# A change to a kernel

A Trainium2 kernel in raw Bass. Each change is traced through the code before it is run; then its result is given, and at the end why.

## The inputs

From the reference program:

~~~python
kernel_name = 'mk_conv_seq_d4_conv_nchw128_73e15d'
~~~

The reference program's inputs, by name, type and shape:

~~~text
x: float32 [4, 128, 64, 64]
L0_conv_gn_w: float32 [128]
L0_conv_gn_b: float32 [128]
L0_conv_qkv_w: float32 [384, 128]
L0_conv_qkv_b: float32 [384]
L0_conv_proj_w: float32 [128, 128]
L0_conv_proj_b: float32 [128]
L1_conv_bias0: float32 [128]
L1_conv_w: float32 [128, 128, 3, 3]
L1_conv_gamma: float32 [128]
L1_conv_beta: float32 [128]
L1_conv_bias1: float32 [128]
L1_conv_alpha: float32 [128]
L1_conv_bias2: float32 [128]
L2_conv_ln_g: float32 [128]
L2_conv_ln_b: float32 [128]
L2_conv_W_in: float32 [128, 512]
L2_conv_b_in: float32 [512]
L2_conv_conv_w: float32 [256, 4]
L2_conv_conv_b: float32 [256]
L2_conv_W_x: float32 [256, 40]
L2_conv_dt_w: float32 [8, 256]
L2_conv_dt_b: float32 [256]
L2_conv_A_log: float32 [256, 16]
L2_conv_D: float32 [256]
L2_conv_W_out: float32 [256, 128]
L2_conv_b_out: float32 [128]
L3_conv_qkv_w: float32 [384, 128]
L3_conv_o1_w: float32 [128, 128]
L3_conv_o2_w: float32 [128, 128]
L3_conv_kln_w: float32 [8, 1, 16]
L3_conv_kln_b: float32 [8, 1, 16]
L3_conv_vln_w: float32 [8, 1, 16]
L3_conv_vln_b: float32 [8, 1, 16]
~~~

## The kernel

This version passes the check below. Parts that the changes do not touch are left out, as marked.

~~~python
from contextlib import ExitStack, contextmanager
import concourse.bass as bass
from concourse import mybir
F32 = mybir.dt.float32
F16 = mybir.dt.float16
BF16 = mybir.dt.bfloat16
ALU = mybir.AluOpType
ACT = mybir.ActivationFunctionType
AX = mybir.AxisListType
B, C, H, W = 4, 128, 64, 64
HW = H * W
N = B * HW
CH = 512
CPB = HW // CH
class Tally:
    def __init__(self, primed=0):
        self.n = primed
        self.loops = []
    def value(self, ahead=0):
        v = self.n + ahead
        for term in self.loops:
            v = term + v
        return v
    def next(self, ahead=0):
        self.n += 1
        return self.value(ahead)
@contextmanager
def counted_loop(eng, count, *tallies):
    before = [t.n for t, _ in tallies]
    with eng.Fori(0, count) as i:
        for t, k in tallies:
            t.loops.append(i * k)
        yield i
        for (t, k), n in zip(tallies, before):
            assert t.n - n == k, (t.n - n, k)
    for (t, k), n in zip(tallies, before):
        t.loops.pop()
        t.n = n + count * k
class Chain:
    def __init__(self, eng, sem):
        self.eng, self.sem, self.done = eng, sem, Tally()
    def step(self, ins):
        ins.then_inc(self.sem, 1)
        self.eng.wait_ge(self.sem, self.done.next())
GROUPS = 8
HEADS = 4
HD = C // HEADS
ET = HW // 128
PAIRS = ET // 2
DT = CH // 128
ABLK = DT * CPB
QBOUND = 4096.0
MROW = 32768.0
def setup_attention(nc, d, X, t):
    with ExitStack() as ctx:
        sem = lambda n: ctx.enter_context(nc.semaphore(n))
        sb = lambda n, s, dt=F32: ctx.enter_context(nc.sbuf_tensor(n, s, dt))
# ... lines 58 to 85 left out
        def _(dve):
            ch = Chain(dve, dve_step)
            for b in range(B):
                dve.wait_ge(x_in[b], 16)
                for k in range(CPB):
                    nc.vector.bn_stats(stats[:, b, k, :], X[:, b * HW + k * CH: b * HW + (k + 1) * CH]).then_inc(dve_step, 1)
                    ch.done.n += 1
                dve.wait_ge(dve_step, ch.done.value())
# ... lines 94 to 110 left out
            for b in range(B):
                xb = X[:, b * HW:(b + 1) * HW]
                nc.vector.tensor_scalar(xb, xb, grp[:, 6, b:b + 1], grp[:, 7, b:b + 1], ALU.mult, ALU.add).then_inc(dve_step, 1)
# ... lines 114 to 126 left out
            ch.step(nc.vector.tensor_copy(row[:], ps[0:1, 16:272]))
            ch.step(nc.vector.tensor_reduce(top[:, 0:1], row[:], AX.X, ALU.max))
            ch.step(nc.vector.tensor_scalar(top[:, 1:2], top[:, 0:1], 1e-3, 1.0 / QBOUND, ALU.max, ALU.mult))
            assert ch.done.n == V_TOP, ch.done.n
            dve.wait_ge(pe_step, 5)
# ... lines 132 to 138 stand in the diff
        @block.tensor
        def _(pe):
            pe.wait_ge(const_in, 16 * len(loads))
            pe.wait_ge(dve_step, V_STAT)
            nc.tensor.matmul(ps[:, 0:B], group_avg[:], cst[:, :, 0], start=True, stop=True).then_inc(pe_step, 1)
# ... lines 144 to 150 left out
            nc.tensor.matmul(ps[0:1, 144:272], bnd[:, 3:4], t.ident[:], start=True, stop=True).then_inc(pe_step, 1)
            pe.wait_ge(dve_step, V_TOP)
            nc.tensor.matmul(ps[:, 300:301], ones_row[:], top[:, 1:2], start=True, stop=True).then_inc(pe_step, 1)
            pe.wait_ge(dve_step, V_TOP + 1)
            nc.tensor.matmul(ps[:, 304:305], t.proj_w[:], vec[:, 2:3], start=True, stop=True).then_inc(pe_step, 1)
V_STAT = B * (CPB + 1)
V_DEV = V_STAT + 4
V_VAR = V_DEV + 1
# ... lines 159 to 164 stand in the diff
        sb = lambda n, s, dt=F32: ctx.enter_context(nc.sbuf_tensor(n, s, dt))
        pst = lambda n, s: ctx.enter_context(nc.psum_tensor(n, s, F32))
# ... lines 167 to 257 stand in the diff
                dve.wait_ge(m_step, ms.next())
                nc.vector.tensor_scalar(MC[:, :, 0], M4[:], -1.0 / MROW, None, ALU.mult).then_inc(m_step, 1)
                dve.wait_ge(m_step, ms.next())
                nc.vector.scalar_tensor_tensor(MC[:, :, 1], M4[:], -1.0 / MROW, MC[:, :, 0], ALU.mult, ALU.subtract).then_inc(m_cols, 1)
# ... lines 262 to 365 stand in the diff
                    m = nc.tensor.matmul(M[96:98, k * 128:(k + 1) * 128], MC[:, k, :], t.ident16[:], start=True, stop=True)
                m.then_inc(m_rows, 1)
            def pair_scores(h, c, j, i):
                if i == 0:
                    pe.wait_ge(exp_done, exf.next())
                e = 2 * j + i
# ... lines 372 to 408 stand in the diff
                        pe.wait_ge(xb_ready, xb.next())
                    for j in range(PAIRS):
                        share = [at[j][k * len(at[j]) // 3:(k + 1) * len(at[j]) // 3] for k in range(3)]
                        if len(at[j]) == 2:
# ... lines 413 to 461 stand in the diff
def binary_conv(nc, d, X):
    with ExitStack() as ctx:
        sem = lambda n: ctx.enter_context(nc.semaphore(n))
        sb = lambda n, s, dt=F32: ctx.enter_context(nc.sbuf_tensor(n, s, dt))
# ... lines 466 to 473 left out
        S = ctx.enter_context(nc.psum_tensor("conv_ps", [128, CPB, CH], F32))
        l1_in, edges, signed, wsigned = sem("l1_in"), sem("edges"), sem("signed"), sem("wsigned")
        cv_mm, cv_out, cv_stat, dve_step, act_step, relu_done, l1_done = (sem(n) for n in
# ... lines 477 to 489 left out
        def _(pe):
            pe.wait_ge(edges, 4)
            pe.wait_ge(wsigned, 1)
            for b in range(B):
                pe.wait_ge(signed, b + 1)
                for k in range(CPB):
                    if b > 0:
                        pe.wait_ge(cv_out, (b - 1) * CPB + k + 1)
# ... lines 498 to 503 left out
        def _(act):
            act.wait_ge(l1_in, 48)
            nc.scalar.activation(ws[:].rearrange("p a b -> p (a b)"), wt[:], ACT.Sign).then_inc(wsigned, 1)
            for b in range(B):
                nc.scalar.activation(XS[:, b, 1:H + 1, 1:W + 1], X[:, b * HW:(b + 1) * HW].rearrange("p (h w) -> p h w", h=H),
                                     ACT.Sign, bias=vec[:, 0:1]).then_inc(signed, 1)
# ... lines 510 to 514 left out
            for b in range(B):
                act.wait_ge(relu_done, 2 * b + 2)
                xb = X[:, b * HW:(b + 1) * HW]
                nc.scalar.activation(xb, xb, ACT.Identity, bias=v[:, 9:10]).then_inc(act_step, 1)
        @block.vector
        def _(dve):
# ... lines 521 to 539 left out
            for b in range(B + 1):
                if b < B:
                    xb = X[:, b * HW:(b + 1) * HW]
# ... lines 543 to 547 left out
                if b >= 1:
                    xb = X[:, (b - 1) * HW:b * HW]
# ... lines 550 to 554 left out
NW = W // WS
# ... lines 556 to 558 left out
NS = 16
SG = 2
GR = NS // SG
DTR = 8
# ... lines 563 to 566 left out
def mamba(nc, d, X):
    with ExitStack() as ctx:
        sem = lambda n: ctx.enter_context(nc.semaphore("l2_" + n))
        sb = lambda n, s, dt=F32: ctx.enter_context(nc.sbuf_tensor("l2_" + n, s, dt))
# ... lines 571 to 574 left out
        ident, avg, ones = sb("ident", [128, 128]), sb("avg", [128, 128]), sb("ones", [128, 128])
        Am = sb("A", [128, DH * NS])
        vec = sb("vec", [128, 22])
        with ExitStack() as c1:
            sb1 = lambda n, s, dt=F32: c1.enter_context(nc.sbuf_tensor("l2_" + n, s, dt))
# ... lines 580 to 603 left out
            def _(dve):
# ... lines 605 to 615 left out
                for h in range(DH):
                    ch.step(nc.vector.tensor_tensor(taps[:, h], w_in[:, h * 128:(h + 1) * 128].unsqueeze(1).to_broadcast([128, KC, 128]),
                                                    ps[:, h, :].rearrange("p (k c) -> p k c", k=KC), ALU.mult))
                    for t in range(KC):
                        before = vec[:, 2 + h:3 + h] if t == 0 else conv_bias[:, h, t - 1:t]
# ... lines 621 to 627 left out
        XC, ZS = sb("xc", [128, 2, DH, CH]), sb("z_silu", [128, 2, DH, CH])
# ... lines 629 to 636 left out
        PB, PC, PY, PF = pst("b_rows", [128, SG, CH]), pst("c_rows_ps", [128, SG, CH]), pst("y_acc", [128, DH, CH]), pst("front", [128, 2, CH])
# ... lines 638 to 640 left out
        var_ln, cv_mm, xc_done, z_mm, zs_done, bc_mm, bc_copied, split, dp_mm = (sem(n) for n in
            ("var_ln", "cv_mm", "xc_done", "z_mm", "zs_done", "bc_mm", "bc_copied", "split", "dp_mm"))
        abs_done, relu_done, exp_done, plus_done, ln_done, delta, dtx_done = (sem(n) for n in
            ("abs_done", "relu_done", "exp_done", "plus_done", "ln_done", "delta", "dtx_done"))
# ... lines 645 to 654 left out
        cols = lambda n: bass.ds(n * CH, CH)
# ... lines 656 to 730 left out
            def chunk(i, q, back, more):
                for g in range(GR):
                    if g == 2 and back:
                        project_out()
                    if g >= 2:
                        accumulate(g - 2)
                    elif back:
                        accumulate(GR - 2 + g)
                    if g < GR - 1:
                        if g != 5 or not more:
                            b_rows(g + 1, q)
                        c_rows(g + 1, q)
                    elif more:
                        spl.n += 5
                        pe.wait_ge(split, spl.value())
                        b_rows(0, 1 - q)
                        c_rows(0, 1 - q)
                    if more:
                        if g == 3 and back:
                            pe.wait_ge(ot_done, ad.next())
                        front(i + 1, 1 - q, g, q)
                state["first"] = False
                if not more:
                    ad.n += 1
# ... lines 755 to 815 left out
            def chunk(i, q, back, more):
                dlt.n += 3
                act.wait_ge(delta, dlt.value())
                decays(q, 0)
                for g in range(GR):
                    act.wait_ge(cb_mm, cbm.next())
                    act.wait_ge(hc_done, hcf.next())
                    nc.scalar.copy(CB[:, g % 2], PC[:]).then_inc(cb_done, 1)
                    if more and g == 5:
                        front(i + 1, 1 - q, 4)
                    if g < GR - 1:
                        decays(q, g + 1)
                    if g == 2 and back:
                        act.wait_ge(op_mm, opm.next())
                        nc.scalar.activation(windows(OT[:]), by_window(PF[:, 0, :]), ACT.Identity, bias=vec[:, 1:2]).then_inc(ot_done, 1)
                    if more and g < GR - 1 and g != 4:
                        front(i + 1, 1 - q, g)
                    if more and g == GR - 2:
                        front(i + 1, 1 - q, g + 1)
# ... lines 835 to 906 left out
            def chunk(i, q, back, more):
                dtxd.n += 1
                dve.wait_ge(dtx_done, dtxd.value())
                for g in range(GR):
                    dve.wait_ge(bb_mm, bbm.next())
                    dve.wait_ge(hc_done, hcf.next())
                    nc.vector.tensor_tensor(HB[:, g % 2], PB[:].unsqueeze(1).to_broadcast([128, DH, SG, CH]),
                                            DTX[:, q].unsqueeze(2).to_broadcast([128, DH, SG, CH]), ALU.mult).then_inc(b_done, 1)
                    if g == 3 and back:
                        residual(i - 1)
                    if more and 1 <= g < GR - 1:
                        front(i + 1, 1 - q, g - 1)
                    if g == GR - 1 and more:
                        front(i + 1, 1 - q, g)
                    dve.wait_ge(b_done, bd.next())
                    dve.wait_ge(da_done, da.next())
                    flat = lambda ap: ap.rearrange("p h k t -> p (h k t)")
                    nc.vector.tensor_tensor_scan(flat(HB[:, g % 2]), flat(DA[:, g % 2]), flat(HB[:, g % 2]), 0.0, ALU.mult, ALU.add).then_inc(scanned, 1)
                    if g == 1 and back:
                        gate(1 - q)
                    if more and g == GR - 2:
                        front(i + 1, 1 - q, g)
# ... lines 929 to 939 left out
            def chunk(i, q, back, more):
                for g in range(GR):
                    pool.wait_ge(scanned, scn.next())
                    pool.wait_ge(cb_done, cbd.next())
                    pool.wait_ge(acc_mm, accf.next())
                    nc.gpsimd.tensor_tensor(HC[:, g % 2], HB[:, g % 2], CB[:, g % 2].unsqueeze(1).to_broadcast([128, DH, SG, CH]), ALU.mult).then_inc(hc_done, 1)
                    hcd.n += 1
                    if g in PAIRED:
                        pool.wait_ge(hc_done, hcd.value())
                        nc.gpsimd.tensor_tensor(HC[:, g % 2, :, 0, :], HC[:, g % 2, :, 0, :], HC[:, g % 2, :, 1, :], ALU.add).then_inc(paired, 1)
# ... lines 950 to 952 left out
TILES = CH // 128
def linear_attention(nc, d, X, out):
    with ExitStack() as ctx:
        sem = lambda n: ctx.enter_context(nc.semaphore(n))
        sb = lambda n, s, dt=F32: ctx.enter_context(nc.sbuf_tensor(n, s, dt))
        kvw, qw, o1, o2, mask, ident = sb("kv_w", [128, 256]), sb("q_w3", [128, 128]), sb("o1_w", [128, 128]), sb("o2_w", [128, 128]), sb("kv_mask", [128, 128]), sb("ident3", [128, 128])
# ... lines 959 to 961 left out
        with ExitStack() as c1:
            sb1 = lambda n, s, dt=F32: c1.enter_context(nc.sbuf_tensor(n, s, dt))
            XB = sb1("x_batch3", [128, HW])
            SQ, KV = sb1("kv_sq", [128, 2, TILES * 256]), sb1("kv_norm", [128, 3, TILES * 256])
            st = sb1("kv_std", [128, 2, TILES * 16])
# ... lines 967 to 971 left out
            xb_ready, kv_mm, sq_done, ss_done, std_done, std_step, scaled, shifted, acc_mm, kvm_done, ai_mm, ai_done, g_mm, g_done, w_step = (
# ... lines 973 to 982 left out
            def _(pe):
                xb, sc, sh, gd, kd, ad = Tally(), Tally(), Tally(), Tally(), Tally(), Tally()
# ... lines 985 to 1068 left out
        U, R, O = sb("gelu_in", [128, 2, CH]), sb("mlp_sum", [128, 2, CH]), sb("out_tile", [128, 4, CH])
        PU, PO = ctx.enter_context(nc.psum_tensor("u_ps", [128, 2, CH], F32)), ctx.enter_context(nc.psum_tensor("o_ps", [128, 2, CH], F32))
        u_mm, u_done, o_mm, r_done, out_done = (sem("mlp_" + n) for n in ("u_mm", "u_done", "o_mm", "r_done", "out_done"))
        stored = [sem(f"mlp_stored{i}") for i in range(4)]
# ... lines 1073 to 1075 left out
        def _(pe):
            for n in range(NC + 1):
                if n < NC:
                    if n >= 2:
                        pe.wait_ge(u_done, n - 1)
                    nc.tensor.matmul(PU[:, n % 2, :], G[:, n // CPB, :], X[:, n * CH:(n + 1) * CH], start=True, stop=True).then_inc(u_mm, 1)
# ... lines 1082 to 1087 left out
        def _(act):
            for n in range(NC + 2):
# ... lines 1090 to 1094 left out
                if n >= 2:
# ... lines 1096 to 1099 left out
                    nc.scalar.activation(O[:, k % 4, :], R[:, k % 2, :], ACT.Gelu).then_inc(out_done, 1)
        @block.vector
        def _(dve):
            for n in range(NC):
# ... lines 1104 to 1106 left out
                nc.vector.tensor_tensor(R[:, n % 2, :], PO[:, n % 2, :], X[:, n * CH:(n + 1) * CH], ALU.add).then_inc(r_done, 1)
        @block.sync
        def _(sp):
            for n in range(NC):
                sp.wait_ge(out_done, n + 1)
                sp.dma_start(out[:, n // CPB, (n % CPB) * CH:(n % CPB + 1) * CH], O[:, n % 4, :]).then_inc(stored[n % 4], 16)
            for i in range(4):
                sp.wait_ge(stored[i], 16 * (NC // 4))
class Kept:
    pass
def program(nc, d, out):
    with ExitStack() as ctx:
        X = ctx.enter_context(nc.sbuf_tensor("x_all", [128, N], F32))
# ... lines 1120 to 1133 stand in the diff
            setup_attention(nc, d, X, t)
            attention(nc, X, t)
        binary_conv(nc, d, X)
        mamba(nc, d, X)
        linear_attention(nc, d, X, out)
def more_arrays(arrays, g, col, np):
# ... lines 1140 to 1147 left out
    arrays["l2_w_bcr"] = np.concatenate([np.tile(two(wx[:, DTR:]), (1, 1, 3)), two(wx[:, :DTR])], axis=2)
# ... lines 1149 to 1154 left out
    arrays["l2_onehot"] = np.tile(np.eye(2 * NS, dtype=np.float32), (3, 1))
# ... lines 1156 to 1160 left out
    for n in "wb":
        kn, vn = g("L3_conv_kln_" + n), g("L3_conv_vln_" + n)
        arrays["l3_ln" + n] = np.tile(np.concatenate([np.reshape(kn, (1, C)), np.reshape(vn, (1, C))], axis=1), (128, 1))
    arrays["l3_mask"] = np.kron(np.eye(H3), np.full((HC3, HC3), 1.0 / HW)).astype(np.float32)
def kernel(**inputs):
    import numpy as np
    import concourse.bacc as bacc
    from concourse.bass_utils import run_bass_kernel_spmd
    g = lambda n: np.asarray(inputs[n])
    col = lambda a: np.reshape(a, (-1, 1))
    arrays = {}
# ... lines 1172 to 1180 stand in the diff
    arrays["l0_vec"] = np.concatenate([col(g("L0_conv_gn_w")), col(g("L0_conv_gn_b")), col(wb[2 * C:]), col(g("L0_conv_proj_b")),
                                       col(wb[:C]), col(wb[C:2 * C]), col(wb[:C]), col(wb[:C])], axis=1)
    cg = C // GROUPS
    arrays["group_avg"] = np.kron(np.eye(GROUPS), np.full((cg, cg), 1.0 / cg)).astype(np.float32)
# ... lines 1185 to 1194 stand in the diff
    d = {}
    for name in arrays:
        arrays[name] = np.ascontiguousarray(arrays[name])
        d[name] = nc.dram_tensor("in_" + name, arrays[name].shape, mybir.dt.from_np(arrays[name].dtype), kind="ExternalInput").ap()
    out = nc.dram_tensor("out", (B, C, HW), F32, kind="ExternalOutput").ap()
    program(nc, d, out.rearrange("b c n -> c b n"))
    r = run_bass_kernel_spmd(nc, [{"in_" + k: v for k, v in arrays.items()}], core_ids=[0])
    return np.reshape(r.results[0]["out"], (B, C, H, W))
~~~

## The check

Each version is built for the chip and then run in the instruction-level simulator with its race detector on. The run must end, and the outputs must be finite and agree with the reference within bounds. A version can fail by a data race, a semaphore race, a deadlock, NaN or inf, wrong values, a read of memory that it has not written, or a refusal by the build. The simulator fills memory that was never written with NaN and refuses most reads of bytes that still belong to an earlier tile.

## Change 1, to the kernel above

~~~diff
--- before.py
+++ after.py
@@ -132,7 +132,9 @@
             ch.step(nc.vector.tensor_copy(t.qk_scale[:, 2:3], ps[:, 300:301]))
             ch.step(nc.vector.reciprocal(t.qk_scale[:, 0:1], t.qk_scale[:, 2:3]))
             ch.step(nc.vector.tensor_scalar(t.qk_scale[:, 1:2], t.qk_scale[:, 2:3], t.qk_scale[:, 2:3], float(C) ** -0.5, ALU.mult, ALU.mult))
-            ch.step(nc.vector.tensor_scalar(t.qk_b[:], t.qk_b[:], t.qk_scale[0:96, 0:1], None, ALU.mult))
+            ch.step(nc.vector.tensor_scalar(t.qk_b[:], t.qk_b[:], t.qk_scale[:, 0:1], None, ALU.mult))
+            qw = t.qk_w[:].rearrange("p h c -> p (h c)")
+            ch.step(nc.vector.tensor_scalar(qw, qw, t.qk_scale[:, 0:1], None, ALU.mult))
             dve.wait_ge(pe_step, 6)
             ch.step(nc.vector.tensor_tensor(t.out_b[:, 0:1], ps[:, 304:305], vec[:, 3:4], ALU.add))
             ch.step(nc.vector.tensor_copy(t.ident16[:], t.ident[:]))
@@ -159,6 +161,10 @@
 V_ABS = V_VAR + 4 + B + 5
 V_BND = V_ABS + 3
 V_TOP = V_BND + 3
+SLOTS = 11
+NP = 8
+SUMMED = [e for e in range(ET) if e % 3 != 2 or e >= 3 * (SLOTS - 1)]
+ADDS = len(SUMMED) - 1
 def attention(nc, X, t):
     with ExitStack() as ctx:
         sem = lambda n: ctx.enter_context(nc.semaphore(n))
@@ -167,91 +173,103 @@
         XB = sb("xn_batch", [128, HW])
         QS = [sb(f"q_stack{i}", [128, HW], F16) for i in range(2)]
         KS = [sb(f"k_stack{i}", [128, HW], F16) for i in range(2)]
-        VS, VN = sb("v_ones", [128, HEADS, ET, HD + 1]), sb("v_next", [128, HEADS, ET, HD + 1])
-        QK32 = sb("qk32", [96, 2, CH])
-        P = sb("probs", [128, 4, 2, CH])
+        VS, VN = sb("v_tiles", [128, HEADS, ET, HD]), sb("v_next", [128, ET, HD])
+        P = sb("probs", [128, NP, 2, CH])
+        PA = sb("prob_sums", [128, 2, CH])
         AO = sb("att_out", [128, HW])
-        OS = sb("out_sums", [128, CH])
-        RS, RD = sb("recip_rows", [128, CH]), sb("recip_diag", [128, DT, 128])
-        R4 = sb("recip", [128, DT])
+        OS, RS = sb("out_sums", [128, CH]), sb("recip_rows", [HD, CH])
         M8 = sb("block_max", [128, DT, CPB])
         M4 = sb("row_max", [128, DT])
         MC = sb("max_cols", [128, DT, 2], F16)
         S, A, O, M = pst("scores", [128, 4, CH]), pst("ring", [128, 2, CH]), pst("out_acc", [128, CH]), pst("misc", [128, CH])
         xb_ready, ready, v_ready = sem("xb_ready"), sem("l0_ready"), sem("v_ready")
-        ring_mm, ring_free, split_done = sem("ring_mm"), sem("ring_free"), sem("split_done")
+        ring_mm, ring_free, prep_mm, hi_done, lo_done = sem("ring_mm"), sem("ring_free"), sem("prep_mm"), sem("hi_done"), sem("lo_done")
         m_step, m_cols, m_rows, m_ready = sem("m_step"), sem("m_cols"), sem("m_rows"), sem("m_ready")
-        b_mm, exp_done, pv_done, o_copied = sem("b_mm"), sem("exp_done"), sem("pv_done"), sem("o_copied")
-        den_mm, den_step, rb_mm, rb_copied, num_mm, ao_done = sem("den_mm"), sem("den_step"), sem("rb_mm"), sem("rb_copied"), sem("num_mm"), sem("ao_done")
+        b_mm, exp_done, pv_done, sum_done, o_copied = sem("b_mm"), sem("exp_done"), sem("pv_done"), sem("sum_done"), sem("o_copied")
+        fin_mm, ln_step, rs_done, ao_done = sem("fin_mm"), sem("ln_step"), sem("rs_done"), sem("ao_done")
         pj_mm, pj_done = sem("pj_mm"), sem("pj_done")
         block = ctx.enter_context(nc.Block())
         LAST = CPB - 1
         cols = lambda c: bass.ds(c * CH, CH)
         rows = lambda h: slice(HD * h, HD * h + HD)
+        last_of = lambda p: max(i for i, e in enumerate(SUMMED) if e // 2 <= p)
+        slot_of = lambda p: (2 * p + 1) // 3
+        slot_at = {3: 0, 4: 1, 6: 2, 7: 3, 9: 4, 10: 5, 12: 6, 13: 7, 15: 8}
+        slot_late = {0: 9, 2: 10}
+        COPY, FIN, RECIP, NUM, PROJ, ADD, PREP, HI, LO, ROWS_AT = 2, 4, 5, 6, 7, 8, 9, 10, 11, PAIRS - 1
         def ring(h, c, more):
             at = [[] for _ in range(PAIRS)]
-            follows = h < HEADS - 1 or more
-            prep = [("prep", 0), ("prep", 1)] if follows else []
-            peak = [("max", n) for n in range(ABLK)] if c < LAST or follows else []
-            vals = [("v", g) for g in range(ET // 4)] if (h, c) == (HEADS - 1, 0) and more else []
-            if c < LAST:
-                todo, first = vals + peak, 0
-                for where, p in zip((6, 18), prep):
-                    todo.insert(where, p)
-            else:
-                at[0] += prep
-                todo, first = peak, 2
-            span = PAIRS - 2 - first
-            for i, what in enumerate(todo):
-                at[first + i * span // len(todo)].append(what)
+            if c < LAST or h < HEADS - 1 or more:
+                for n in range(ABLK):
+                    at[n * (PAIRS - 2) // ABLK].append(("max", n))
+            if (h, c) == (HEADS - 1, 0) and more:
+                for g in range(ET // 4):
+                    at[4 + g].append(("v", g))
             return at
         ringed = lambda h, c, more: sum(len(x) for x in ring(h, c, more))
+        prepped = lambda h, more: h < HEADS - 1 or more
         RING = sum(ringed(h, c, True) for h in range(HEADS) for c in range(CPB))
         CHUNKS = HEADS * CPB
-        DEN, RB, NUM, PROJ, ROWS_AT = 2, 4, 6, 8, PAIRS - 1
         def batches(eng, batch, tallies):
             with counted_loop(eng, B - 1, *tallies) as b:
                 batch(b, True)
             batch(B - 1, False)
-        def heads(eng, chunk, more, tallies):
+        def heads(eng, chunk, tallies):
             for h in range(HEADS):
-                chunk(h, 0, (h - 1, LAST) if h > 0 else None)
-                with counted_loop(eng, LAST - 1, *tallies(h)) as turn:
-                    chunk(h, turn + 1, (h, turn))
-                chunk(h, LAST, (h, LAST - 1))
+                chunk(h, 0, 0, (h - 1, LAST) if h > 0 else None)
+                with counted_loop(eng, (LAST - 1) // 2, *[(x, 2 * k) for x, k in tallies(h)]) as turn:
+                    chunk(h, turn * 2 + 1, 1, (h, turn * 2))
+                    chunk(h, turn * 2 + 2, 0, (h, turn * 2 + 1))
+                chunk(h, LAST, 1, (h, LAST - 1))
+        is_last = lambda c: isinstance(c, int) and c == LAST
         @block.gpsimd
         def _(pool):
-            for i, (what, v) in enumerate(((VN[:, :, :, HD:HD + 1], 1.0), (KS[0][96:128, :], MROW), (KS[1][96:128, :], MROW), (OS[:], 1.0))):
+            for i, (what, v) in enumerate(((KS[0][96:128, :], MROW), (KS[1][96:128, :], MROW))):
                 nc.gpsimd.memset(what, v).then_inc(ready, 1)
                 pool.wait_ge(ready, i + 1)
+            pool.wait_ge(ready, 3)
+            ex, pv, sm = Tally(2), Tally(SLOTS), Tally(ADDS)
+            def batch(b, more):
+                def chunk(h, c, q, before):
+                    for i, e in enumerate(SUMMED[1:]):
+                        if i == 0:
+                            pool.wait_ge(pv_done, pv.value())
+                        if i == 0 or e // 2 != SUMMED[i] // 2:
+                            pool.wait_ge(exp_done, ex.value(e // 2 + 1))
+                        if i > 0:
+                            pool.wait_ge(sum_done, sm.value())
+                        src = lambda k: P[:, (k // 2) % NP, k % 2, :]
+                        nc.gpsimd.tensor_tensor(PA[:, q, :], src(0) if i == 0 else PA[:, q, :], src(e), ALU.add).then_inc(sum_done, 1)
+                        sm.n += 1
+                    ex.n += PAIRS
+                    pv.n += SLOTS
+                heads(pool, chunk, lambda h: [(ex, PAIRS), (pv, SLOTS), (sm, ADDS)])
+            batches(pool, batch, [(ex, PAIRS * CHUNKS), (pv, SLOTS * CHUNKS), (sm, ADDS * CHUNKS)])
         @block.vector
         def _(dve):
-            for s, k in ((ring_free, 2), (exp_done, 2), (pv_done, 4), (o_copied, 1), (pj_done, 1)):
-                nc.vector.memset(R4[:, 0:1], 0.0).then_inc(s, k)
+            for s, k in ((ring_free, 2), (exp_done, 2), (pv_done, 2 * SLOTS), (sum_done, ADDS), (o_copied, 1), (pj_done, 1), (ready, 1)):
+                nc.vector.memset(M4[:, 0:1], 0.0).then_inc(s, k)
                 dve.wait_ge(s, k)
-            dve.wait_ge(ready, 4)
-            rmm, rfr, split = Tally(), Tally(2), Tally()
-            ms, mr, dm, ds_, nm, pj, pjd = Tally(), Tally(), Tally(), Tally(), Tally(), Tally(), Tally()
-            def entry(what, nh, nc_, c):
+            dve.wait_ge(ready, 3)
+            rmm, rfr, ppm, hid = Tally(), Tally(2), Tally(), Tally()
+            ms, mr, rsd, pj, pv = Tally(), Tally(), Tally(), Tally(), Tally(2 * SLOTS)
+            def entry(what):
                 kind, n = what
                 bank = A[:, rmm.n % 2, :]
                 dve.wait_ge(ring_mm, rmm.next())
                 if kind == "max":
-                    nc.vector.reduce_max(M8[:, n // CPB, n % CPB:n % CPB + 1], bank, AX.X).then_inc(ring_free, 1)
-                elif kind == "v":
-                    nc.vector.tensor_copy(VN[:, :, 4 * n:4 * n + 4, 0:HD].rearrange("p h t c -> p t h c"),
-                                          bank.rearrange("p (t h c) -> p t h c", t=4, h=HEADS)).then_inc(ring_free, 1)
+                    nc.vector.reduce_max(M8[:, n % DT, n // DT:n // DT + 1], bank, AX.X).then_inc(ring_free, 1)
                 else:
-                    st, lo = ((QS, slice(32, 64)), (KS, slice(64, 96)))[n]
-                    st = st[c[0] % 2]
-                    nc.vector.tensor_scalar(QK32[:, n, :], bank[0:96], t.qk_scale[0:96, 0:1], t.qk_b[:, 2 * c[0] + n:2 * c[0] + n + 1],
-                                            ALU.mult, ALU.add).then_inc(ring_free, 1)
-                    dve.wait_ge(ring_free, rfr.value(1))
-                    nc.vector.tensor_copy(st[0:96, cols(c[1])], QK32[:, n, :]).then_inc(split_done, 1)
-                    dve.wait_ge(split_done, split.next())
-                    nc.vector.tensor_tensor(st[lo, cols(c[1])], QK32[lo, n, :], st[lo, cols(c[1])], ALU.subtract).then_inc(split_done, 1)
-                    dve.wait_ge(split_done, split.next())
+                    quad = bank.rearrange("p (t h c) -> p t h c", t=4, h=HEADS)
+                    nc.vector.tensor_copy(VS[:, 0:HEADS - 1, 4 * n:4 * n + 4, :].rearrange("p h t c -> p t h c"), quad[:, :, 0:HEADS - 1, :])
+                    nc.vector.tensor_copy(VN[:, 4 * n:4 * n + 4, :], quad[:, :, HEADS - 1, :]).then_inc(ring_free, 1)
                 rfr.n += 1
+            def split_low(h, c):
+                dve.wait_ge(prep_mm, ppm.next())
+                dve.wait_ge(hi_done, hid.next())
+                qs, ks = QS[h % 2], KS[h % 2]
+                nc.vector.scalar_tensor_tensor(qs[64:96, cols(c)], M[0:32, :], t.qk_b[0:32, h:h + 1], qs[0:32, cols(c)], ALU.add, ALU.subtract)
+                nc.vector.scalar_tensor_tensor(ks[32:64, cols(c)], M[64:96, :], t.qk_b[64:96, h:h + 1], ks[64:96, cols(c)], ALU.add, ALU.subtract).then_inc(lo_done, 1)
             def row_max(nh, nc_):
                 dve.wait_ge(ring_free, rfr.value())
                 nc.vector.reduce_max(M4[:], M8[:], AX.X).then_inc(m_step, 1)
@@ -262,104 +280,114 @@
                 dve.wait_ge(m_rows, mr.next())
                 nc.vector.tensor_copy(QS[nh % 2][96:98, cols(nc_)], M[96:98, :]).then_inc(m_ready, 1)
             def finish(j, b, h, c):
-                if j == DEN:
-                    dve.wait_ge(den_mm, dm.next())
-                    nc.vector.reciprocal(R4[:], M[:, 0:DT]).then_inc(den_step, 1)
-                    dve.wait_ge(den_step, ds_.next())
-                    nc.vector.tensor_tensor(RD[:], t.ident[:].unsqueeze(1).to_broadcast([128, DT, 128]), R4[:].unsqueeze(2).to_broadcast([128, DT, 128]),
-                                            ALU.mult).then_inc(den_step, 1)
-                    ds_.n += 1
                 if j == NUM:
-                    dve.wait_ge(num_mm, nm.next())
-                    nc.vector.tensor_tensor(AO[rows(h), cols(c)], M[rows(h), :], RS[rows(h), :], ALU.mult).then_inc(ao_done, 1)
-                if j == PROJ and h == HEADS - 1:
+                    dve.wait_ge(rs_done, rsd.next())
+                    nc.vector.tensor_tensor(AO[rows(h), cols(c)], M[0:HD, :], RS[:], ALU.mult).then_inc(ao_done, 1)
+                if j == ADD and h == HEADS - 1:
                     dve.wait_ge(pj_mm, pj.next())
                     xc = X[:, bass.ds(b * HW + c * CH, CH)]
                     nc.vector.scalar_tensor_tensor(xc, M[:], t.out_b[:, 0:1], xc, ALU.add, ALU.add).then_inc(pj_done, 1)
-                    pjd.n += 1
             def batch(b, more):
-                def chunk(h, c, before):
+                def chunk(h, c, q, before):
                     at = ring(h, c if isinstance(c, int) else 1, more)
-                    last = isinstance(c, int) and c == LAST
+                    last = is_last(c)
                     nxt = ((h + 1) % HEADS, 0) if last else (h, c + 1)
                     for j in range(PAIRS):
                         for what in at[j]:
-                            entry(what, *nxt, ((h + 1) % HEADS, c))
+                            if what == ("v", 0):
+                                dve.wait_ge(pv_done, pv.value())
+                            entry(what)
                         if before:
                             finish(j, b, *before)
-                        if j == ROWS_AT and (not last or h < HEADS - 1 or more):
+                        if j == LO and prepped(h, more):
+                            split_low((h + 1) % HEADS, c)
+                        if j == ROWS_AT and (not last or prepped(h, more)):
                             row_max(*nxt)
+                    pv.n += SLOTS
                     if last and h == HEADS - 2 and more:
                         nc.vector.tensor_copy(XB[:], X[:, bass.ds((b + 1) * HW, HW)]).then_inc(xb_ready, 1)
-                heads(dve, chunk, more, lambda h: [(rmm, ringed(h, 1, more)), (rfr, ringed(h, 1, more)), (split, 4 if h < HEADS - 1 or more else 0), (ms, 2), (mr, 1),
-                                                   (dm, 1), (ds_, 2), (nm, 1), (pj, int(h == HEADS - 1)), (pjd, int(h == HEADS - 1))])
-                for j in (DEN, NUM, PROJ):
+                heads(dve, chunk, lambda h: [(rmm, ringed(h, 1, more)), (rfr, ringed(h, 1, more)), (ppm, int(prepped(h, more))), (hid, int(prepped(h, more))),
+                                             (ms, 2), (mr, 1), (rsd, 1), (pj, int(h == HEADS - 1)), (pv, SLOTS)])
+                for j in (NUM, ADD):
                     finish(j, b, HEADS - 1, LAST)
                 if more:
-                    nc.vector.tensor_copy(VS[:], VN[:]).then_inc(v_ready, 1)
+                    nc.vector.tensor_copy(VS[:, HEADS - 1], VN[:]).then_inc(v_ready, 1)
             nc.vector.tensor_copy(XB[:], X[:, 0:HW]).then_inc(xb_ready, 1)
             for g in range(ET // 4):
-                entry(("v", g), 0, 0, None)
+                entry(("v", g))
             for c in range(CPB):
-                for n in range(2):
-                    entry(("prep", n), 0, 0, (0, c))
+                split_low(0, c)
             for n in range(ABLK):
-                entry(("max", n), 0, 0, None)
+                entry(("max", n))
             dve.wait_ge(ring_free, rfr.value())
-            nc.vector.tensor_copy(VS[:], VN[:]).then_inc(v_ready, 1)
+            nc.vector.tensor_copy(VS[:, HEADS - 1], VN[:]).then_inc(v_ready, 1)
             row_max(0, 0)
-            batches(dve, batch, [(rmm, RING), (rfr, RING), (split, 4 * CHUNKS), (ms, 2 * CHUNKS), (mr, CHUNKS), (dm, CHUNKS), (ds_, 2 * CHUNKS),
-                                 (nm, CHUNKS), (pj, CPB), (pjd, CPB)])
+            batches(dve, batch, [(rmm, RING), (rfr, RING), (ppm, CHUNKS), (hid, CHUNKS), (ms, 2 * CHUNKS), (mr, CHUNKS), (rsd, CHUNKS), (pj, CPB),
+                                 (pv, SLOTS * CHUNKS)])
         @block.scalar
         def _(act):
-            act.wait_ge(ready, 4)
-            bm, pv_free, rb, ofr = Tally(), Tally(), Tally(), Tally()
+            act.wait_ge(ready, 3)
+            bm, pv, sm, fin, lns, ppm = Tally(), Tally(2 * SLOTS), Tally(ADDS), Tally(), Tally(), Tally()
+            nc.scalar.preload_act_table_set("natural_log_exp_and_others")
+            def split_high(h, c):
+                act.wait_ge(prep_mm, ppm.next())
+                qs, ks = QS[h % 2], KS[h % 2]
+                bias = lambda r: t.qk_b[r, h:h + 1]
+                for dst, r in ((qs[0:64, cols(c)], slice(0, 64)), (ks[64:96, cols(c)], slice(64, 96)), (ks[0:32, cols(c)], slice(96, 128))):
+                    e = nc.scalar.activation(dst, M[r, :], ACT.Identity, bias=bias(r))
+                e.then_inc(hi_done, 1)
             def copy_sums():
-                act.wait_ge(pv_done, ofr.next())
-                nc.scalar.copy(OS[0:HD + 1, :], O[0:HD + 1, :])
-                nc.scalar.copy(OS[64:64 + HD + 1, :], O[64:64 + HD + 1, :]).then_inc(o_copied, 1)
-            def copy_recip(h):
-                act.wait_ge(rb_mm, rb.next())
-                nc.scalar.copy(RS[rows(h), :], M[rows(h), :]).then_inc(rb_copied, 1)
+                act.wait_ge(pv_done, pv.value())
+                nc.scalar.copy(OS[0:97, :], O[0:97, :]).then_inc(o_copied, 1)
+            def reciprocal():
+                act.wait_ge(fin_mm, fin.next())
+                nc.scalar.activation(RS[:], M[HD:2 * HD, :], ACT.Ln).then_inc(ln_step, 1)
+                act.wait_ge(ln_step, lns.next())
+                nc.scalar.activation(RS[:], RS[:], ACT.Exp, scale=-1.0).then_inc(rs_done, 1)
             def batch(b, more):
-                def chunk(h, c, before):
+                def chunk(h, c, q, before):
                     for j in range(PAIRS):
+                        if j % 2 == 0:
+                            p = (j + 1) % NP + (NP if j < NP else 0)
+                            act.wait_ge(pv_done, pv.value(slot_of(p) + 1 - (SLOTS if j < NP else 0)))
+                            act.wait_ge(sum_done, sm.value(last_of(p) - (ADDS if j < NP else 0)))
                         act.wait_ge(b_mm, bm.next())
-                        act.wait_ge(pv_done, pv_free.next())
-                        nc.scalar.activation(P[:, j % 4, :, :], S[:, 2 * (j % 2):2 * (j % 2) + 2, :], ACT.Exp,
+                        nc.scalar.activation(P[:, j % NP, :, :], S[:, 2 * (j % 2):2 * (j % 2) + 2, :], ACT.Exp,
                                              scale=t.qk_scale[:, 1:2]).then_inc(exp_done, 1)
-                        if before and j == 0:
-                            act.wait_ge(pv_done, pv_free.value(3))
-                            nc.scalar.copy(OS[0:HD + 1, :], O[0:HD + 1, :])
-                            nc.scalar.copy(OS[64:64 + HD + 1, :], O[64:64 + HD + 1, :]).then_inc(o_copied, 1)
-                        if before and j == RB:
-                            copy_recip(before[0])
-                heads(act, chunk, more, lambda h: [(bm, PAIRS), (pv_free, PAIRS), (rb, 1)])
-                act.wait_ge(pv_done, pv_free.value(4))
-                nc.scalar.copy(OS[0:HD + 1, :], O[0:HD + 1, :])
-                nc.scalar.copy(OS[64:64 + HD + 1, :], O[64:64 + HD + 1, :]).then_inc(o_copied, 1)
-                copy_recip(HEADS - 1)
-            batches(act, batch, [(bm, PAIRS * CHUNKS), (pv_free, PAIRS * CHUNKS), (rb, CHUNKS)])
+                        if before and j == COPY:
+                            copy_sums()
+                        if before and j == RECIP:
+                            reciprocal()
+                        if j == HI and prepped(h, more):
+                            split_high((h + 1) % HEADS, c)
+                    pv.n += SLOTS
+                    sm.n += ADDS
+                heads(act, chunk, lambda h: [(bm, PAIRS), (pv, SLOTS), (sm, ADDS), (fin, 1), (lns, 1), (ppm, int(prepped(h, more)))])
+                copy_sums()
+                reciprocal()
+            for c in range(CPB):
+                split_high(0, c)
+            batches(act, batch, [(bm, PAIRS * CHUNKS), (pv, SLOTS * CHUNKS), (sm, ADDS * CHUNKS), (fin, CHUNKS), (lns, CHUNKS), (ppm, CHUNKS)])
         @block.tensor
         def _(pe):
-            pe.wait_ge(ready, 4)
-            xb, vr, rfr, rix, spl, mc, mrd = Tally(), Tally(), Tally(), Tally(), Tally(), Tally(), Tally()
-            exf, exd, ocf, oc, dsd, rbc, aod, pjd = Tally(), Tally(2), Tally(), Tally(1), Tally(), Tally(), Tally(), Tally(1)
-            def entry(what, nh, nc_, c):
+            pe.wait_ge(ready, 3)
+            xb, vr, rfr, lod, mc, mrd = Tally(), Tally(), Tally(), Tally(), Tally(), Tally()
+            exf, ex, sm, oc, aod, pjd = Tally(), Tally(2), Tally(ADDS), Tally(1), Tally(), Tally(1)
+            def entry(what, nh, nc_):
                 kind, n = what
                 bank = A[:, rfr.n % 2, :]
                 pe.wait_ge(ring_free, rfr.next())
                 if kind == "max":
-                    m = nc.tensor.matmul(bank, QS[nh % 2][0:96, bass.ds(nc_ * CH + (n // CPB) * 128, 128)],
-                                         KS[nh % 2][0:96, (n % CPB) * CH:(n % CPB + 1) * CH], start=True, stop=True)
-                elif kind == "v":
+                    m = nc.tensor.matmul(bank, QS[nh % 2][0:96, bass.ds(nc_ * CH + (n % DT) * 128, 128)],
+                                         KS[nh % 2][0:96, (n // DT) * CH:(n // DT + 1) * CH], start=True, stop=True)
+                else:
                     for k in range(4):
                         e = 4 * n + k
                         m = nc.tensor.matmul(bank[:, k * 128:(k + 1) * 128], XB[:, e * 128:(e + 1) * 128], t.v_w[:], start=True, stop=True)
-                else:
-                    m = nc.tensor.matmul(bank[0:96], t.qk_w[:, c[0], n, :], XB[:, cols(c[1])], start=True, stop=True)
-                    spl.n += 2
                 m.then_inc(ring_mm, 1)
+            def prep(h, c):
+                nc.tensor.matmul(M[:], t.qk_w[:, h, :], XB[:, cols(c)], start=True, stop=True).then_inc(prep_mm, 1)
+                lod.n += 1
             def max_rows():
                 pe.wait_ge(m_cols, mc.next())
                 for k in range(DT):
@@ -372,37 +400,31 @@
                 m = nc.tensor.matmul(S[:, 2 * (j % 2) + i, :], KS[h % 2][0:98, e * 128:(e + 1) * 128], QS[h % 2][0:98, cols(c)], start=True, stop=True)
                 if i == 1:
                     m.then_inc(b_mm, 1)
-            def pair_out(h, j, i):
-                if i == 0:
-                    pe.wait_ge(exp_done, exd.next())
-                    if j == 0:
-                        pe.wait_ge(o_copied, ocf.next())
-                m = nc.tensor.matmul(O[64 * i:64 * i + HD + 1, :], VS[:, h, 2 * j + i, :], P[:, j % 4, i, :],
-                                     start=(j == 0), stop=(j == PAIRS - 1))
-                if i == 1:
-                    m.then_inc(pv_done, 1)
+            def slot(k, h, q, ago):
+                first, final = k == 0, k == SLOTS - 1
+                if first:
+                    pe.wait_ge(o_copied, oc.value())
+                if final:
+                    pe.wait_ge(sum_done, sm.value(ADDS - ago * ADDS))
+                e = 3 * k
+                pe.wait_ge(exp_done, ex.value((e + 1 if final else e + 2) // 2 + 1 - ago * PAIRS))
+                prob = lambda e: P[:, (e // 2) % NP, e % 2, :]
+                for g in range(2 if final else 3):
+                    nc.tensor.matmul(O[HD * g:HD * g + HD, :], VS[:, h, e + g, :], prob(e + g), start=first, stop=(k == SLOTS - 1 - g // 2))
+                nc.tensor.matmul(O[96:97, :], t.ones[:, 0:1], PA[:, q, :] if final else prob(e + 2), start=first, stop=final).then_inc(pv_done, 1)
             def finish(j, h, c):
-                if j == DEN:
-                    pe.wait_ge(o_copied, oc.next())
-                    for k in range(DT):
-                        m = nc.tensor.matmul(M[:, k:k + 1], OS[0:97, k * 128:(k + 1) * 128], t.sel[0:97, 1, 0:1], start=True, stop=True)
-                    m.then_inc(den_mm, 1)
-                if j == RB:
-                    dsd.n += 2
-                    pe.wait_ge(den_step, dsd.value())
-                    nc.tensor.matmul(M[rows(h), :], t.ones[:, 0:HD], RD[:].rearrange("p k c -> p (k c)"), start=True, stop=True).then_inc(rb_mm, 1)
-                if j == NUM:
-                    pe.wait_ge(rb_copied, rbc.next())
-                    nc.tensor.matmul(M[rows(h), :], t.sel[0:97, 0, :], OS[0:97, :], start=True, stop=True).then_inc(num_mm, 1)
+                if j == FIN:
+                    pe.wait_ge(o_copied, oc.value())
+                    nc.tensor.matmul(M[0:2 * HD, :], t.sel[:], OS[0:97, :], start=True, stop=True).then_inc(fin_mm, 1)
                     aod.n += 1
                 if j == PROJ and h == HEADS - 1:
                     pe.wait_ge(ao_done, aod.value())
                     nc.tensor.matmul(M[:], t.proj_w[:], AO[:, cols(c)], start=True, stop=True).then_inc(pj_mm, 1)
                     pjd.n += 1
             def batch(b, more):
-                def chunk(h, c, before):
+                def chunk(h, c, q, before):
                     at = ring(h, c if isinstance(c, int) else 1, more)
-                    last = isinstance(c, int) and c == LAST
+                    last = is_last(c)
                     nxt = ((h + 1) % HEADS, 0) if last else (h, c + 1)
                     pe.wait_ge(m_ready, mrd.next())
                     if h == HEADS - 1 and isinstance(c, int) and c == 0 and more:
@@ -413,49 +435,63 @@
                             share = [at[j][:1], [], at[j][1:]]
                         def entries(k):
                             for what in share[k]:
-                                if what == ("max", 0) and last:
-                                    pe.wait_ge(split_done, spl.value())
-                                entry(what, *nxt, ((h + 1) % HEADS, c))
-                        out = (h, j - 1) if j >= 1 else (before[0], PAIRS - 1) if before else None
+                                if what == ("max", ABLK - DT) and last:
+                                    pe.wait_ge(lo_done, lod.value())
+                                entry(what, *nxt)
                         pair_scores(h, c, j, 0)
                         entries(0)
                         pair_scores(h, c, j, 1)
                         entries(1)
-                        if j == ROWS_AT and (not last or h < HEADS - 1 or more):
-                            if before:
-                                pe.wait_ge(ao_done, aod.value())
-                            if not before or before[0] == HEADS - 1:
+                        if j == ROWS_AT and (not last or prepped(h, more)):
+                            if prepped(h, more):
+                                pe.wait_ge(lo_done, lod.value())
+                            elif before:
                                 pe.wait_ge(pj_done, pjd.value())
                             max_rows()
-                        if out:
-                            pair_out(*out, 0)
-                            pair_out(*out, 1)
-                        else:
-                            pe.wait_ge(v_ready, vr.next())
+                        if j in slot_late and before:
+                            slot(slot_late[j], before[0], 1 - q, 1)
+                        if j == COPY and before:
+                            oc.n += 1
+                        if j in slot_at:
+                            if not before and j == 3:
+                                pe.wait_ge(v_ready, vr.next())
+                            slot(slot_at[j], h, q, 0)
                         entries(2)
                         if before:
                             finish(j, *before)
-                heads(pe, chunk, more, lambda h: [(rfr, ringed(h, 1, more)), (spl, 4 if h < HEADS - 1 or more else 0), (mc, 1), (mrd, 1), (exf, PAIRS), (exd, PAIRS),
-                                                  (ocf, 1), (oc, 1), (dsd, 2), (rbc, 1), (aod, 1), (pjd, int(h == HEADS - 1))])
-                pair_out(HEADS - 1, PAIRS - 1, 0)
-                pair_out(HEADS - 1, PAIRS - 1, 1)
-                pe.wait_ge(pj_done, pjd.value())
+                        if j == PREP and prepped(h, more):
+                            if before:
+                                pe.wait_ge(ao_done, aod.value())
+                                if before[0] == HEADS - 1:
+                                    pe.wait_ge(pj_done, pjd.value())
+                            prep((h + 1) % HEADS, c)
+                    ex.n += PAIRS
+                    sm.n += ADDS
+                heads(pe, chunk, lambda h: [(rfr, ringed(h, 1, more)), (lod, int(prepped(h, more))), (mc, 1), (mrd, 1), (exf, PAIRS), (ex, PAIRS), (sm, ADDS),
+                                            (oc, 1), (aod, 1), (pjd, int(h == HEADS - 1))])
+                for j in sorted(slot_late):
+                    slot(slot_late[j], HEADS - 1, 1, 1)
+                oc.n += 1
                 if more:
                     pe.wait_ge(m_ready, mrd.value(1))
-                for j in (DEN, RB, NUM, PROJ):
+                else:
+                    pe.wait_ge(pj_done, pjd.value())
+                for j in (FIN, PROJ):
                     finish(j, HEADS - 1, LAST)
+                pe.wait_ge(pj_done, pjd.value())
             pe.wait_ge(xb_ready, xb.next())
             for g in range(ET // 4):
-                entry(("v", g), 0, 0, None)
+                entry(("v", g), 0, 0)
             for c in range(CPB):
-                for n in range(2):
-                    entry(("prep", n), 0, 0, (0, c))
-            pe.wait_ge(split_done, spl.value())
+                if c > 0:
+                    pe.wait_ge(lo_done, lod.value())
+                prep(0, c)
+            pe.wait_ge(lo_done, lod.value())
             for n in range(ABLK):
-                entry(("max", n), 0, 0, None)
+                entry(("max", n), 0, 0)
             max_rows()
-            batches(pe, batch, [(xb, 1), (vr, 1), (rfr, RING), (spl, 4 * CHUNKS), (mc, CHUNKS), (mrd, CHUNKS), (exf, PAIRS * CHUNKS), (exd, PAIRS * CHUNKS),
-                                (ocf, CHUNKS), (oc, CHUNKS), (dsd, 2 * CHUNKS), (rbc, CHUNKS), (aod, CHUNKS), (pjd, CPB)])
+            batches(pe, batch, [(xb, 1), (vr, 1), (rfr, RING), (lod, CHUNKS), (mc, CHUNKS), (mrd, CHUNKS), (exf, PAIRS * CHUNKS), (ex, PAIRS * CHUNKS),
+                                (sm, ADDS * CHUNKS), (oc, CHUNKS), (aod, CHUNKS), (pjd, CPB)])
 PAD = H + 2
 ROWS = CH // W
 TAPS = 9
@@ -1120,14 +1156,14 @@
         with ExitStack() as l0:
             sb = lambda n, s, dt=F32: l0.enter_context(nc.sbuf_tensor(n, s, dt))
             t = Kept()
-            t.qk_w = sb("qk_w", [128, HEADS, 2, 96])
+            t.qk_w = sb("qk_w", [128, HEADS, 128])
             t.qk_full = sb("qk_full", [128, 256])
             t.v_w = sb("v_w", [128, 128])
             t.proj_w = sb("proj_w", [128, 128])
-            t.qk_b = sb("qk_b", [96, 2 * HEADS])
+            t.qk_b = sb("qk_b", [128, HEADS])
             t.ident = sb("ident", [128, 128])
             t.ident16 = sb("ident16", [128, 128], F16)
-            t.sel = sb("sel", [97, 2, HD])
+            t.sel = sb("sel", [97, 2 * HD])
             t.ones = sb("ones_sq", [128, HD])
             t.qk_scale = sb("qk_scale", [128, 4])
             t.out_b = sb("out_b", [128, 1])
@@ -1172,9 +1208,9 @@
     arrays["x"] = np.reshape(g("x"), (B, C, HW)).transpose(1, 0, 2)
     w, wb = g("L0_conv_qkv_w"), g("L0_conv_qkv_b")
     wq = np.reshape(w[:2 * C], (2, HEADS, HD, C)).transpose(3, 1, 0, 2)
-    arrays["qk_w"] = np.tile(wq[:, :, :, None, :], (1, 1, 1, 3, 1)).reshape(C, HEADS, 2, 3 * HD)
-    bq = np.reshape(wb[:2 * C], (2, HEADS, HD)).transpose(2, 1, 0)
-    arrays["qk_b"] = np.tile(bq[None], (3, 1, 1, 1)).reshape(3 * HD, 2 * HEADS)
+    arrays["qk_w"] = np.repeat(wq[:, :, :, None, :], 2, axis=3).reshape(C, HEADS, 4 * HD)
+    bq = np.reshape(wb[:2 * C], (2, HEADS, HD)).transpose(0, 2, 1)
+    arrays["qk_b"] = np.repeat(bq[:, None], 2, axis=1).reshape(4 * HD, HEADS)
     arrays["qk_full"] = w[:2 * C].T
     arrays["v_w"] = w[2 * C:].T
     arrays["proj_w"] = g("L0_conv_proj_w").T
@@ -1185,10 +1221,10 @@
     arrays["ones_row"] = np.ones((1, 128), np.float32)
     arrays["ones"] = np.ones((128, HD), np.float32)
     arrays["ident"] = np.eye(128, dtype=np.float32)
-    sel = np.zeros((97, 2, HD), np.float32)
-    for half in (0, 64):
-        sel[half:half + HD, 0, :] = np.eye(HD)
-        sel[half + HD, 1, :] = 1.0
+    sel = np.zeros((97, 2 * HD), np.float32)
+    for i in range(3):
+        sel[HD * i:HD * i + HD, 0:HD] = np.eye(HD)
+    sel[96, HD:] = 1.0
     arrays["sel"] = sel
     more_arrays(arrays, g, col, np)
     nc = bacc.Bacc("TRN2", target_bir_lowering=False, num_devices=1)
~~~

### Trace

1. Hunks in order.
- Setup: `qk_b` is scaled on all partitions, and a new step scales `qk_w` in place.
- Constants: `SLOTS=11`, `NP=8`, `SUMMED`, `ADDS`.
- Attention head: VS/VN reshaped, P grows to 8 pairs, PA is new, QK32, RD and R4 go, RS is [32, 512]. Semaphores `prep_mm, hi_done, lo_done, sum_done, fin_mm, ln_step, rs_done` are new.
- GpSimd: two memsets on `ready`, then the probability sums. DVE primes seven semaphores, `ready` among them.
- DVE: new entry, `split_low`, `finish`. ACT: `split_high`, reciprocal by Ln/Exp. PE: `prep`, `slot`, `finish`.
- Host: `qk_w`, `qk_b` and `sel` get new layouts.

2. Setup. The assert on `V_TOP` stands before the added step, and the last printed PE waits are `V_TOP` and `V_TOP + 1`, so neither moves. Q and K come from `qk_w`, and weights and bias now both carry 1/s, which equals the old evacuation.

3. Layout of M after `prep`. The repeat on axis 3 gives columns q, q, k, k. ACT writes qs[0:64]=q hi twice, ks[64:96]=k hi, ks[0:32]=k hi. DVE writes qs[64:96]=q lo and ks[32:64]=k lo. Row products are qhi·khi, qhi·klo, qlo·khi, so three terms as intended. In `split_low`, in0 is PSUM; the SBUF tensor and pointer scalar share quadrant 0 in the first instruction and quadrant 2 in the second. Legal, with no pair of SBUF tensor inputs in different quadrants.

4. Slots. ET=32. Tiles 2,5,..,29 are ten, so SUMMED has 22 members and ADDS=21. Slot k takes tiles 3k..3k+2 into O rows 0, 32, 64, and row 96 takes tile 3k+2, or PA at k=10. Four groups are open in one bank. Do their starts clear each other? The Trainium skill's PSUM page makes the zero region bank × 32-partition quadrant, and each group has its own quadrant. Stops: g=0,1 at k=10, g=2 at k=9.

5. P reuse. ACT at even j waits for pair p. j=0: p=9, slot 6 of the previous chunk. j=4: p=13, slot 9, issued by PE at j=0. j=6: p=15, slot 10, issued at j=2. j=8: p=1, slot 1. j=14: p=7, slot 5, issued at PE j=10. With `pv` starting at 22, chunk 0 asks at most 22 for j<8, already primed. For sums, `last_of(15)`=21 and 21+21-21=21 is primed. Odd j is covered by the even wait, since p names the pair j+1 will overwrite. PE slot waits reach pair at most j-2: slot 0 at j=3 needs pair 1, slot 8 at j=15 needs pair 13, late slot 10 needs pair 15 of the former chunk. No cycle here.

6. GpSimd. Chunk n waits `pv_done` ≥ 11+11n, meaning chunk n-2's slots ended, so PA[q] is free. Every pair change waits `exp_done`, and each add but a chunk's first waits for the former add through `sum_done`. Final slot: PE's `sm.value(0)` is 21+21(n+1), all sums of chunk n.

7. Bank M. PE writes it at FIN (4), PROJ (7), PREP (9), rows (15). PROJ waits `ao_done`; PREP waits `ao_done` and, for head 3, `pj_done`; rows wait `lo_done`. In the final batch, chunk (3,0) rows wait only `pj_done`. Could DVE's NUM read still be open? `max_rows` also waits `m_cols`, which DVE raises at j=15 after NUM at j=6 on a strict FIFO engine, and NUM itself waited `rs_done` from ACT. Ordered. The tail waits `m_ready` or `pj_done` before FIN, then `pj_done` again.

8. OS and RS. Copy at ACT j=2 waits `pv.value()`, all 11 slots. PE raises `oc.n` at j=2, and slot 0 at j=3 waits for it. O[0:97] has every row written. `sel` gives the numerator in rows 0:32 and the denominator in 32:64. ACT's Ln overwrites RS only after a FIN that follows DVE's former NUM. Ln and Exp share the preloaded set named by the skill's ScalarE page.

9. Ring. Max n goes to j=n*14//32, key block n//4. n=28 lands at j=12 and waits `lo_done`; DVE splits at j=11 and ACT at j=10, which needs only scores 10. No cycle. Bank parity: 40 startup entries, 64 per loop trip, 1032 per batch, all even. M8 index [n%4, n//4] agrees with PE's operand choice.

10. V. VS heads 0..2 are rewritten from j=4 of chunk (3,0), after `pv_done` covers head 2's last slots. Head 3 is copied in the tail after the ADD, then `v_ready`. The VS view keeps three free dimensions. XB is reloaded after `split_low` of (2,7), which waited the last prep.

11. Loop counts. `ms` 2, `mr` 1, `rsd` 1, `ppm`/`hid`/`lod` 1 when prepped, `oc` and `aod` 1, doubled per trip. Totals per batch: 31 chunks with `before` plus a tail give 32; `pj` 7+1=8. They match. Space: the changed buffers go from about 59 to 60 KiB per partition, total near 193 KiB of about 208.

12. Priming. DVE's list now ends with `(ready, 1)`: a memset increments `ready`, then `dve.wait_ge(ready, 1)`. GpSimd meanwhile runs `nc.gpsimd.memset(what, v).then_inc(ready, 1)` and `pool.wait_ge(ready, i + 1)` for i=0,1. Is anything ordering DVE's increment against those waits? DVE waits only on its own semaphores before it; GpSimd waits on nothing of DVE's. Values: if DVE adds first, `ready` is 1 and GpSimd's wait for 1 passes with its first memset unfinished. If GpSimd adds first, DVE's wait for 1 passes on that increment, before its own memset completes. Then GpSimd's wait for 2 can be met by its first memset plus DVE's. Before the change only GpSimd raised `ready`, so each wait named one increment.

13. Does that harm data? The common wait is for 3, the full total, and orders everything later. The memsets touch KS[0], KS[1] and M4, all disjoint. So no bytes race and values stay right. The ambiguity is still real: three waits can be met by different unordered increments. A detector that checks semaphores themselves would report this right at the start of attention.

14. Weighing. Slot recycling, M sharing, loop counts and layouts close. The riskiest data access, ACT's overwrite of P under GpSimd's adds, closes on `act.wait_ge(sum_done, sm.value(last_of(p) - ...))`. The remaining fault is `ready`, shared by two engines with intermediate waits. It exists on every schedule and comes first. The forecast is a semaphore race, with notable doubt, since the final wait for 3 makes it harmless in effect.

Verdict before the run: it fails with a semaphore race (chance of passing: 42 in 100).

### Result

The version failed with a semaphore race.

~~~text
SemaphoreRace: DVE (I-4584) waits for semaphore $109 l0_ready >= 1, which can be met by Pool (I-222) (incremented it to 1) and also by DVE (I-4582) (incremented it to 2): on hardware the wait may pass after either.
~~~

## Trying a fix

Steps 12 and 13 found this fault. The message's DVE wait for `l0_ready >= 1` is the loop's `dve.wait_ge(s, k)` at `(ready, 1)`; I-222 is a GpSimd memset and I-4582 DVE's. DVE's increment must be ordered after both GpSimd increments.

~~~diff
--- before.py
+++ after.py
@@ -248,7 +248,9 @@
         @block.vector
         def _(dve):
-            for s, k in ((ring_free, 2), (exp_done, 2), (pv_done, 2 * SLOTS), (sum_done, ADDS), (o_copied, 1), (pj_done, 1), (ready, 1)):
+            for s, k in ((ring_free, 2), (exp_done, 2), (pv_done, 2 * SLOTS), (sum_done, ADDS), (o_copied, 1), (pj_done, 1)):
                 nc.vector.memset(M4[:, 0:1], 0.0).then_inc(s, k)
                 dve.wait_ge(s, k)
+            dve.wait_ge(ready, 2)
+            nc.vector.memset(M4[:, 0:1], 0.0).then_inc(ready, 1)
             dve.wait_ge(ready, 3)
             rmm, rfr, ppm, hid = Tally(), Tally(2), Tally(), Tally()
~~~

DVE raises `ready` only after its wait for 2, so the waits for 1 and 2 can be met by GpSimd's memsets alone. The total stays 3, so every wait for 3 still covers both memsets and the priming. GpSimd needs nothing from DVE before its second increment, so no cycle arises. No buffer or count changes. The remaining doubt is a second fault that the early stop hid in the slot, bank or loop schedule. Chance of passing: 79 in 100.

The patched version passed the check.

The run confirms that the race on `ready` is gone and that no further fault shows in the check; the patched version was not run on a chip. The patch cures the fault. It gives up only the overlap of DVE's last priming memset with GpSimd's two. "DVE's increment must be ordered after both GpSimd increments" is too strong: a semaphore of DVE's own, awaited beside `ready`, would also have cured it.

## Why change 1 failed

For a wait for at least a count, an increment that the wait did not count is safe when it is ordered after the wait or after the increments that the wait counted. The message applies that rule. Before the change, GpSimd's own wait after each memset put its increments in order.

On a chip harm is unlikely by the code. The waits for 3 need all three increments and stand before any use of the memset bytes. The early waits guard only memsets on `KS[0]`, `KS[1]` and `M4`, which do not overlap. What an early pass exposes is a GpSimd memset still in flight beside the next, disjoint one. Not run on a chip.

The trace in hindsight. The forecast was right, and step 12 decided it.

Step 9 is too broad in "1032 per batch". Four heads of eight chunks with 32 max entries give 1024, plus 8 value entries is 1032, which is right for a batch with `more`; the last batch has 31 × 32 = 992. The parity claim holds for both.

Step 4 is too broad in "Slot k takes tiles 3k..3k+2": slot 10 takes only tiles 30 and 31 (`range(2 if final else 3)`). Its group and stop claims hold.

Step 5 holds in "PE slot waits reach pair at most j-2", the late slots included: late slot 9 at j=0 reaches tile 29, pair 14 of the former chunk, which is two pairs back, and late slot 10 at j=2 reaches pair 15 of that chunk, which is three pairs back.

The result settles the doubt of step 14 about whether a later full wait excuses the early ones. The patched version keeps the full total of 3 and passes, so only the order of the increments was at fault.

To carry over. When a change adds a second engine's increment to a semaphore that already has waits below its full total, check for each such wait that every increment it does not count is ordered after the wait, or after the increments that it counts. The counted increments may come in any order among themselves. A later wait for the full total does not clear the earlier waits in this checker.
